# Attention kernels: batching the masked per-node maximum by groups of edge tiles and building one-hot blocks for eight tiles at once

A Trainium2 kernel in raw Bass, reviewed for correctness before it was run.

## The reference

~~~python
import numpy as np
import jax
import jax.numpy as jnp
def _softmax(x, axis=-1):
    return jax.nn.softmax(x, axis=axis)
def _gelu(x):
    return jax.nn.gelu(x, approximate=True)
def _silu(x):
    return jax.nn.silu(x)
def _sigmoid(x):
    return jax.nn.sigmoid(x)
def _layernorm(x, axis=-1, eps=1e-05):
    m = jnp.mean(x, axis=axis, keepdims=True)
    v = jnp.var(x, axis=axis, keepdims=True)
    return (x - m) / jnp.sqrt(v + eps)
def _scatter_add(tgt, idx, src, axis=0):
    return tgt.at[idx].add(src)
def _segment_sum(src, seg, n):
    return jax.ops.segment_sum(src, seg, n)
kernel_name = 'mk_gnn_preln_d4_gnn_r8_a1b998'
def setup_inputs(seed: int=0):
    np.random.seed(seed)
    _w = jnp.asarray
    def _rec_inputs():
        import jax
        import jax.numpy as jnp
        _gk = jax.random.key(seed)
        x = -0.0002117 + 1 * jax.random.normal(jax.random.fold_in(_gk, 1), (6250, 256), jnp.float32)
        src = jax.random.randint(jax.random.fold_in(_gk, 2), (100000,), 0, 6250, jnp.int32)
        dst = jax.random.randint(jax.random.fold_in(_gk, 3), (100000,), 0, 6250, jnp.int32)
        _o = jnp.argsort(dst, stable=True)
        src = src[_o]
        dst = dst[_o]
        edge_type_11 = jax.random.randint(jax.random.fold_in(_gk, 13), (100000,), 0, 11, jnp.int32)
        edge_type_8 = jax.random.randint(jax.random.fold_in(_gk, 14), (100000,), 0, 8, jnp.int32)
        return (x, src, dst, edge_type_11, edge_type_8)
    x, src, dst, edge_type_11, edge_type_8 = _rec_inputs()
    def _L0_gnn_setup():
        import jax, jax.numpy as jnp
        import numpy as np
        NUM_NODES = 12500
        HIDDEN = 256
        NUM_EDGES = 200000
        def _sage_conv(x, edge_index, w_l, w_r, b):
            src, dst = (edge_index[0], edge_index[1])
            n = x.shape[0]
            nbr_sum = jax.ops.segment_sum(x[src], dst, num_segments=n)
            deg = jax.ops.segment_sum(jnp.ones((src.shape[0],), x.dtype), dst, num_segments=n)
            nbr_mean = nbr_sum / jnp.maximum(deg, 1.0)[:, None]
            return nbr_mean @ w_l.T + x @ w_r.T + b
        key = jax.random.key(seed)
        ks = jax.random.split(key, 8)
        def glorot(k, shape):
            lim = float(np.sqrt(6.0 / (shape[0] + shape[1])))
            return jax.random.uniform(k, shape, jnp.float32, -lim, lim)
        return {'node_features': jax.random.normal(ks[0], (NUM_NODES, HIDDEN), jnp.float32), 'w1_l': glorot(ks[1], (HIDDEN, HIDDEN)), 'w1_r': glorot(ks[2], (HIDDEN, HIDDEN)), 'b1': jnp.zeros((HIDDEN,), jnp.float32), 'w2_l': glorot(ks[3], (HIDDEN, HIDDEN)), 'w2_r': glorot(ks[4], (HIDDEN, HIDDEN)), 'b2': jnp.zeros((HIDDEN,), jnp.float32), 'edge_index': jax.random.randint(ks[5], (2, NUM_EDGES), 0, NUM_NODES, jnp.int64)}
    _L0_gnn_all = _L0_gnn_setup()
    _L0_gnn_in = {k: v for k, v in _L0_gnn_all.items() if k in ('w1_l', 'w1_r', 'b1', 'w2_l', 'w2_r', 'b2')}
    del _L0_gnn_all
    def _L1_gnn_setup():
        import jax, jax.numpy as jnp
        import numpy as np
        N, E, R, H, D = (3750, 37500, 8, 8, 32)
        IN_F = 256
        NEG_SLOPE = 0.2
        key = jax.random.key(seed)
        k = jax.random.split(key, 6)
        x = jax.random.normal(k[0], (N, IN_F), dtype=jnp.float32)
        W = jax.random.normal(k[1], (R, H * D, IN_F), dtype=jnp.float32) * 0.05
        attn_src = jax.random.normal(k[2], (H, D), dtype=jnp.float32) * 0.1
        attn_dst = jax.random.normal(k[3], (H, D), dtype=jnp.float32) * 0.1
        edge_index = jax.random.randint(k[4], (2, E), 0, N, dtype=jnp.int64) if jax.config.read('jax_enable_x64') else jax.random.randint(k[4], (2, E), 0, N, dtype=jnp.int32)
        edge_type = jax.random.randint(k[5], (E,), 0, R, dtype=edge_index.dtype)
        return dict(x=x, W=W, attn_src=attn_src, attn_dst=attn_dst, edge_index=edge_index, edge_type=edge_type)
    _L1_gnn_all = _L1_gnn_setup()
    _L1_gnn_in = {k: v for k, v in _L1_gnn_all.items() if k in ('W', 'attn_src', 'attn_dst')}
    del _L1_gnn_all
    def _L2_gnn_setup():
        import jax, jax.numpy as jnp
        import numpy as np
        N = 12500
        E = 400000
        D_IN = 256
        D_OUT = 256
        NUM_REL = 10
        key = jax.random.key(seed)
        k1, k2, k3, k4, k5, k6 = jax.random.split(key, 6)
        x = jax.random.normal(k1, (N, D_IN), dtype=jnp.float32)
        edge_index = jax.random.randint(k2, (2, E), 0, N, dtype=jnp.int64)
        rel = jax.random.randint(k3, (E,), 0, NUM_REL + 1, dtype=jnp.int64)
        stdv = 1.0 / np.sqrt(D_OUT)
        weight = jax.random.uniform(k4, (D_IN, D_OUT), dtype=jnp.float32, minval=-stdv, maxval=stdv)
        bias = jax.random.uniform(k5, (D_OUT,), dtype=jnp.float32, minval=-stdv, maxval=stdv)
        alpha = jax.random.normal(k6, (NUM_REL + 1, 1), dtype=jnp.float32)
        alpha = alpha.at[0].set(0.0)
        return {'x': x, 'edge_index': edge_index, 'rel': rel, 'weight': weight, 'bias': bias, 'alpha': alpha}
    _L2_gnn_all = _L2_gnn_setup()
    _L2_gnn_in = {k: v for k, v in _L2_gnn_all.items() if k in ('weight', 'bias', 'alpha')}
    del _L2_gnn_all
    def _L3_gnn_setup():
        import jax, jax.numpy as jnp
        import numpy as np
        N_NODES = 12500
        N_EDGES = 200000
        IN_DIM = 256
        HID = 64
        HEADS = 2
        OUT_DIM = 256
        NEG_SLOPE = 0.2
        key = jax.random.key(seed)
        ks = jax.random.split(key, 10)
        feat = jax.random.normal(ks[0], (N_NODES, IN_DIM), dtype=jnp.float32)
        src = jax.random.randint(ks[1], (N_EDGES,), 0, N_NODES)
        dst = jax.random.randint(ks[2], (N_EDGES,), 0, N_NODES)
        W = jax.random.normal(ks[3], (IN_DIM, HEADS * HID), dtype=jnp.float32) * 0.05
        attn_l = jax.random.normal(ks[4], (HEADS, HID), dtype=jnp.float32) * 0.05
        attn_r = jax.random.normal(ks[5], (HEADS, HID), dtype=jnp.float32) * 0.05
        gat_bias = jnp.zeros((HEADS * HID,), dtype=jnp.float32)
        lin_W = jax.random.normal(ks[6], (HEADS * HID, OUT_DIM), dtype=jnp.float32) * 0.05
        lin_b = jnp.zeros((OUT_DIM,), dtype=jnp.float32)
        return {'feat': feat, 'src': src, 'dst': dst, 'W': W, 'attn_l': attn_l, 'attn_r': attn_r, 'gat_bias': gat_bias, 'lin_W': lin_W, 'lin_b': lin_b}
    _L3_gnn_all = _L3_gnn_setup()
    _L3_gnn_in = {k: v for k, v in _L3_gnn_all.items() if k in ('W', 'attn_l', 'attn_r', 'gat_bias', 'lin_W', 'lin_b')}
    del _L3_gnn_all
    return {'x': x, 'src': src, 'dst': dst, 'edge_type_11': edge_type_11, 'edge_type_8': edge_type_8, 'L0_gnn_w1_l': _L0_gnn_in['w1_l'], 'L0_gnn_w1_r': _L0_gnn_in['w1_r'], 'L0_gnn_b1': _L0_gnn_in['b1'], 'L0_gnn_w2_l': _L0_gnn_in['w2_l'], 'L0_gnn_w2_r': _L0_gnn_in['w2_r'], 'L0_gnn_b2': _L0_gnn_in['b2'], 'L1_gnn_W': _L1_gnn_in['W'], 'L1_gnn_attn_src': _L1_gnn_in['attn_src'], 'L1_gnn_attn_dst': _L1_gnn_in['attn_dst'], 'L2_gnn_weight': _L2_gnn_in['weight'], 'L2_gnn_bias': _L2_gnn_in['bias'], 'L2_gnn_alpha': _L2_gnn_in['alpha'], 'L3_gnn_W': _L3_gnn_in['W'], 'L3_gnn_attn_l': _L3_gnn_in['attn_l'], 'L3_gnn_attn_r': _L3_gnn_in['attn_r'], 'L3_gnn_gat_bias': _L3_gnn_in['gat_bias'], 'L3_gnn_lin_W': _L3_gnn_in['lin_W'], 'L3_gnn_lin_b': _L3_gnn_in['lin_b']}
def reference(x, src, dst, edge_type_11, edge_type_8, L0_gnn_w1_l, L0_gnn_w1_r, L0_gnn_b1, L0_gnn_w2_l, L0_gnn_w2_r, L0_gnn_b2, L1_gnn_W, L1_gnn_attn_src, L1_gnn_attn_dst, L2_gnn_weight, L2_gnn_bias, L2_gnn_alpha, L3_gnn_W, L3_gnn_attn_l, L3_gnn_attn_r, L3_gnn_gat_bias, L3_gnn_lin_W, L3_gnn_lin_b):
    import jax
    import jax.numpy as jnp
    def _L0_gnn_ref(node_features, w1_l, w1_r, b1, w2_l, w2_r, b2, edge_index):
        import jax, jax.numpy as jnp
        import numpy as np
        NUM_NODES = 12500
        HIDDEN = 256
        NUM_EDGES = 200000
        def _sage_conv(x, edge_index, w_l, w_r, b):
            src, dst = (edge_index[0], edge_index[1])
            n = x.shape[0]
            nbr_sum = jax.ops.segment_sum(x[src], dst, num_segments=n)
            deg = jax.ops.segment_sum(jnp.ones((src.shape[0],), x.dtype), dst, num_segments=n)
            nbr_mean = nbr_sum / jnp.maximum(deg, 1.0)[:, None]
            return nbr_mean @ w_l.T + x @ w_r.T + b
        h = _sage_conv(node_features, edge_index, w1_l, w1_r, b1)
        h = jax.nn.relu(h)
        out = _sage_conv(h, edge_index, w2_l, w2_r, b2)
        return out
    def _L1_gnn_ref(x, W, attn_src, attn_dst, edge_index, edge_type):
        import jax, jax.numpy as jnp
        import numpy as np
        N, E, R, H, D = (3750, 37500, 8, 8, 32)
        IN_F = 256
        NEG_SLOPE = 0.2
        n = x.shape[0]
        r = W.shape[0]
        h, d = attn_src.shape
        h_all = jnp.einsum('nf,rof->rno', x, W).reshape(r, n, h, d)
        src, dst = (edge_index[0], edge_index[1])
        h_src = h_all[edge_type, src]
        h_dst = h_all[edge_type, dst]
        scores = jnp.einsum('ehd,hd->eh', h_src, attn_src) + jnp.einsum('ehd,hd->eh', h_dst, attn_dst)
        scores = jnp.where(scores > 0, scores, NEG_SLOPE * scores)
        amax = jnp.maximum(jax.ops.segment_max(scores, dst, num_segments=n), 0.0)
        w = jnp.exp(scores - amax[dst])
        denom = jax.ops.segment_sum(w, dst, num_segments=n) + 1e-12
        w = w / denom[dst]
        msg = h_src * w[..., None]
        out = jax.ops.segment_sum(msg, dst, num_segments=n)
        return out.reshape(n, h * d)
    def _L2_gnn_ref(x, edge_index, rel, weight, bias, alpha):
        import jax, jax.numpy as jnp
        import numpy as np
        N = 12500
        E = 400000
        D_IN = 256
        D_OUT = 256
        NUM_REL = 10
        w = alpha[rel, 0]
        support = x @ weight
        row, col = (edge_index[0], edge_index[1])
        out = jax.ops.segment_sum(w[:, None] * support[col], row, num_segments=x.shape[0])
        out = out + jax.ops.segment_sum(w[:, None] * support[row], col, num_segments=x.shape[0])
        return out + bias
    def _L3_gnn_ref(feat, src, dst, W, attn_l, attn_r, gat_bias, lin_W, lin_b):
        import jax, jax.numpy as jnp
        import numpy as np
        N_NODES = 12500
        N_EDGES = 200000
        IN_DIM = 256
        HID = 64
        HEADS = 2
        OUT_DIM = 256
        NEG_SLOPE = 0.2
        N = feat.shape[0]
        H, D = attn_l.shape
        h = (feat @ W).reshape(N, H, D)
        el = jnp.sum(h * attn_l[None], axis=-1)
        er = jnp.sum(h * attn_r[None], axis=-1)
        e = jax.nn.leaky_relu(el[src] + er[dst], NEG_SLOPE)
        m = jax.ops.segment_max(e, dst, num_segments=N)
        ee = jnp.exp(e - m[dst])
        s = jax.ops.segment_sum(ee, dst, num_segments=N)
        alpha = ee / s[dst]
        out = jax.ops.segment_sum(alpha[:, :, None] * h[src], dst, num_segments=N)
        out = out + gat_bias.reshape(1, H, D)
        out = jax.nn.relu(out.reshape(N, H * D))
        return jax.nn.relu(out @ lin_W + lin_b)
    edge_index = jnp.stack([src, dst])
    h = jnp.maximum(_layernorm(x, axis=-1), 0.0)
    x = x + _L0_gnn_ref(h, L0_gnn_w1_l, L0_gnn_w1_r, L0_gnn_b1, L0_gnn_w2_l, L0_gnn_w2_r, L0_gnn_b2, edge_index)
    h = jnp.maximum(_layernorm(x, axis=-1), 0.0)
    x = x + _L1_gnn_ref(h, L1_gnn_W, L1_gnn_attn_src, L1_gnn_attn_dst, edge_index, edge_type_8)
    h = jnp.maximum(_layernorm(x, axis=-1), 0.0)
    x = x + _L2_gnn_ref(h, edge_index, edge_type_11, L2_gnn_weight, L2_gnn_bias, L2_gnn_alpha)
    h = jnp.maximum(_layernorm(x, axis=-1), 0.0)
    x = x + _L3_gnn_ref(h, src, dst, L3_gnn_W, L3_gnn_attn_l, L3_gnn_attn_r, L3_gnn_gat_bias, L3_gnn_lin_W, L3_gnn_lin_b)
    return x
_drawn_inputs = setup_inputs
def setup_inputs(seed=0):
    import zlib
    import numpy as np
    out = dict(_drawn_inputs(seed))
    spreads = {'L0_gnn_b1': (0.0, 0.1),
     'L0_gnn_b2': (0.0, 0.1),
     'L3_gnn_gat_bias': (0.0, 0.8),
     'L3_gnn_lin_b': (0.0, 0.686)}
    factors = {'L1_gnn_attn_src': 2.861,
     'L1_gnn_attn_dst': 3.577,
     'L2_gnn_bias': 8.0,
     'L3_gnn_W': 3.541,
     'L3_gnn_attn_l': 8.0,
     'L3_gnn_attn_r': 8.0,
     'L3_gnn_lin_W': 2.897}
    for name, (base, spread) in spreads.items():
        noise = np.random.default_rng([zlib.crc32(name.encode()), seed]).standard_normal(out[name].shape)
        drawn = base * np.exp(spread * noise) if base else spread * noise
        out[name] = jnp.asarray(drawn.astype(out[name].dtype))
    for name, factor in factors.items():
        out[name] = (out[name] * factor).astype(out[name].dtype)
    return out
~~~

## The kernel before

This version passed the check below.

Parts that the change does not touch are left out, as marked.

~~~python
import math
from contextlib import ExitStack, contextmanager
import concourse.bass as bass
from concourse import mybir
F32 = mybir.dt.float32
BF16 = mybir.dt.bfloat16
I32 = mybir.dt.int32
ALU = mybir.AluOpType
ACT = mybir.ActivationFunctionType
AX_X = mybir.AxisListType.X
P = 128
N, D, E = 6250, 256, 100000
NB = -(-N // P)
NPAD = NB * P
LAST = N - (NB - 1) * P
EC = E // P
EREST = E - EC * P
CE = EC + 1
G = 8
RING = 2 * G
T = -(-(E // P + NB) // RING) * RING
NIT = T // RING
NH = T // G
U = 7
NI = NB // U
# ... lines 26 to 29 left out
BITS = P.bit_length()
ACCW = D + H1
NEG = 1e30
EPS = 1e-5
SCAT_HALVES = ((0, 6), (6, 11))
SG = 11
NSG = EC // SG
class Box:
# ... lines 38 to 46 left out
    def sb(self, name, shape, dt=F32):
        return self.stack.enter_context(self.nc.sbuf_tensor(f"{self.tag}_{name}", shape, dt))
    def ps(self, name, shape, dt=F32):
        return self.stack.enter_context(self.nc.psum_tensor(f"{self.tag}_{name}", shape, dt))
    def sem(self, name):
        self.sems.append(self.nc.alloc_semaphore(f"{self.tag}_{name}"))
# ... lines 53 to 77 left out
def sort_edges(nc, c, ends, t8_d, t11_d, alpha_d, rec_d, pads_d, todo_d, by_dst, by_src):
    with Box(nc, "so") as box:
# ... lines 80 to 121 left out
        with nc.Block() as block:
            @block.sync
            def _(sp):
                sp.wait_ge(filled, 1)
                sources = ((ends[0], raw[0]), (ends[1], raw[1]), (t8_d, t8), (t11_d, t11))
                for d, s in sources:
                    sp.dma_start(s[:, 0:EC], d[0:EC * P].rearrange("(p c) -> p c", p=P)).then_inc(loaded, 16)
                    sp.dma_start(s[0:EREST, EC:CE], d[EC * P:E].rearrange("(p c) -> p c", c=1)).then_inc(loaded, 16)
                sp.dma_start(alpha[:, :], alpha_d.rearrange("r o -> o r").broadcast_to([P, R11])).then_inc(loaded, 16)
                for d in (rec_d, pads_d):
                    sp.dma_start(d.rearrange("(p t) f -> p t f", p=P), pads[:, :, :]).then_inc(padded, 16)
# ... lines 133 to 140 left out
            def _(pool):
                pool.iota(tile_no[:, :], pattern=[[1, T]], base=0, channel_multiplier=0,
                          allow_small_or_imprecise_dtypes=True).then_inc(iota_made, 1)
                pool.iota(spare[:, :], pattern=[[P, T]], base=P * T - EC * P, channel_multiplier=1).then_inc(iota_made, 1)
                pool.wait_ge(padded, 32)
                with nc.gpsimd.Fori(0, NSG) as g:
# ... lines 147 to 182 left out
            def _(dve):
# ... lines 184 to 197 left out
                dve.wait_ge(loaded, 16 * 9)
                def place(k, records, order):
                    nc.vector.tensor_scalar(bucket_i[:, :], raw[k][:, :], 7, None, ALU.arith_shift_right)
                    nc.vector.tensor_copy(records[:, :, 0], raw[1 - k][:, :])
# ... lines 202 to 243 left out
                def row(out, lanes, a, b):
                    nc.vector.scalar_tensor_tensor(out=out, in0=posi[0:lanes, a:b], scalar=float(T),
                                                   in1=slot_t[0:lanes, a:b], op0=ALU.mult, op1=ALU.add)
                def tile_buckets(k, order):
                    dve.wait_ge(end_summed, k + 1)
                    nc.vector.tensor_copy(endT[:, :], ps_end[:, :])
# ... lines 250 to 293 left out
class Consts:
    pass
def gather_sum(nc, tag, c, order, index, table, acc, width, weighted=False, count=False, clear=True):
    cols = width + (1 if count else 0)
    with Box(nc, tag) as box:
# ... lines 299 to 309 left out
        with nc.Block() as block:
# ... lines 311 to 330 left out
            def _(pe):
                pe.sem_inc(summed, RING)
                with nc.tensor.Fori(0, NIT) as g:
                    for u in range(RING):
                        if u % G == 0:
                            pe.wait_ge(landed[u // G], g * (16 * G) + 16 * G)
                        pe.wait_ge(hot_made, g * RING + (u + 1))
                        pe.wait_ge(added, g * RING + (u + 1))
                        nc.tensor.matmul(part[u % 4][:, 0:cols], hot[:, u, :], rows[:, u, 0:cols],
                                         start=True, stop=True).then_inc(summed, 1)
            @block.vector
            def _(dve):
# ... lines 343 to 348 left out
                def one_hots(tile0, h):
                    for u in range(h * G, h * G + G):
                        t = tile0 + (u - h * G)
                        nc.vector.tensor_scalar(hot[:, u, :], c.iota[:, :], order.local[:, bass.ds(t, 1)],
                                                order.weight[:, bass.ds(t, 1)] if weighted else None,
                                                ALU.is_equal, ALU.mult if weighted else ALU.bypass).then_inc(hot_made, 1)
                one_hots(0, 0)
                with nc.vector.Fori(0, NIT) as g:
# ... lines 357 to 413 left out
def transpose_weights(nc, tag, c, pairs, raw=None):
    with Box(nc, tag) as box:
        raw = raw or [box.sb(f"raw{k}", [P, w_d.shape[0] // P, w_d.shape[1]]) for k, (w_d, _) in enumerate(pairs)]
        turned = [box.ps(f"turned{k}", [P, 512]) for k in range(2)]
        loaded, turns, copied = box.sem("loaded"), box.sem("turned"), box.sem("copied")
        blocks = [(raw[k][:, oc, fc * P:(fc + 1) * P], wT[:, fc, oc * P:(oc + 1) * P])
# ... lines 420 to 438 left out
def project(nc, tag, c, sources, weights, cols, finish, before=None, load=None):
    chunks = sum(n for _, n, _ in sources)
    with Box(nc, tag) as box:
        stage = box.sb("stage", [P, 4, chunks * P])
        turned_sb = box.sb("turned_sb", [P, 4, chunks * P])
        turned = [box.ps(f"turned{k}", [P, 512]) for k in range(2)]
        result = [box.ps(f"result{k}", [P, 512]) for k in range(2)]
        ready, staged, turns, copied, product, finished, got = (
            box.sem(n) for n in ("ready", "staged", "turned", "copied", "product", "finished", "got"))
        with nc.Block() as block:
# ... lines 449 to 453 left out
            def _(act):
                act.wait_ge(ready, 1)
                with nc.scalar.Fori(0, NI) as i:
                    for u in range(U):
# ... lines 458 to 460 left out
                        for k, (src, n, scale) in enumerate(sources):
                            a = src[:, bass.ds(b, 1), 0:n * P].rearrange("p o d -> p (o d)")
                            last = nc.scalar.activation(stage[:, u % 4, at:at + n * P], a, ACT.Copy,
                                                        scale=1.0 if scale is None else scale[:, bass.ds(b, 1)])
                            last.then_inc(staged, 1)
                            at += n * P
            @block.tensor
            def _(pe):
                def turn(b, u):
                    pe.wait_ge(staged, b * len(sources) + len(sources))
                    pe.wait_ge(copied, b + (U if u == 0 else U - 1))
                    for k in range(chunks):
                        last = nc.tensor.transpose(turned[u % 2][:, k * P:(k + 1) * P],
                                                   stage[:, u % 4, k * P:(k + 1) * P], c.ident[:, :])
                    last.then_inc(turns, 1)
                pe.wait_ge(ready, 1)
                with nc.tensor.Fori(0, NI) as i:
                    turn(i * U, 0)
                    for u in range(U):
# ... lines 480 to 484 left out
                        for k in range(chunks):
                            last = nc.tensor.matmul(result[u % 2][:, 0:cols], turned_sb[:, u % 4, k * P:(k + 1) * P],
                                                    weights[k], start=(k == 0), stop=(k == chunks - 1))
                        last.then_inc(product, 1)
            @block.vector
            def _(dve):
# ... lines 491 to 508 left out
def flat(ap):
    return ap.rearrange("p o d -> p (o d)")
def buckets_of(nc, engine, order, tile, n=G):
    _, values = nc.values_load_multi_w_load_instructions(
        order.tile_bucket[0:1, bass.ds(tile, n)], engines=[engine], min_val=0, max_val=NB - 1,
        skip_runtime_bounds_check_because="a count of buckets, clipped to NB - 1 where it is made")
    return values
# ... lines 516 to 523 left out
def attention_max(nc, tag, c, order, index, table, H, R, dst_scores, score, top, x, x_d, later=None):
    with Box(nc, tag) as box:
        src = box.sb("src", [P, 4, G, H])
        hot = box.sb("hot", [P, 2, G, P], BF16)
        hotT = box.sb("hotT", [P, G, P])
        typed = box.sb("typed", [P, G, R])
        picked = box.sb("picked", [P, G, R, H])
        s = box.sb("s", [P, G, H])
        rest = box.sb("rest", [P, G, H])
        rows = 3 * H + 2 * BITS
        parts = box.sb("parts", [P, G, rows], BF16)
        partsT = box.sb("partsT", [rows, G * P], BF16)
        pick = box.sb("pick", [P, H, rows], BF16)
        pickT = box.sb("pickT", [rows, H * P], BF16)
        head_diff = box.sb("head_diff", [P, H, 3, H])
        node = box.sb("node", [P, 1], I32)
        bit = box.sb("bit", [P, BITS], I32)
        node_bits = box.sb("node_bits", [P, 1, BITS], I32)
        local = box.sb("local", [P, G], I32)
        edge_bits = box.sb("edge_bits", [P, G, BITS], I32)
        tile_top = box.sb("tile_top", [P, G, H])
        idx = box.sb("idx", [P, 4, G], I32)
        todo = box.sb("todo", [P, 2, G, 5], I32)
        ps_hot = box.ps("ps_hot", [P, G, P], BF16)
        ps_dst = box.ps("ps_dst", [P, 512])
        ps_parts = box.ps("ps_parts", [P, G * P], BF16)[0:rows, :]
        big = [box.ps(f"big{k}", [P, H * P]) for k in range(2)]
        names = ("ready", "held", "staged", "hot_made", "hot_turned", "hot_copied", "dst_spread", "scored",
                 "parts_turned", "parts_copied", "masked", "reduced", "topped", "indices_made", "pick_made", "x_stored")
        (ready, held, staged, hot_made, hot_turned, hot_copied, dst_spread, scored, parts_turned, parts_copied,
         masked, reduced, topped, indices_made, pick_made, x_stored) = (box.sem(n) for n in names)
        landed = [box.sem(f"landed{h}") for h in range(4)]
        fed = [box.sem(f"fed{h}") for h in range(2)]
        scattered = [box.sem(f"scattered{h}") for h in range(2)]
        with nc.Block() as block:
            @block.sync
            def _(sp):
                sp.dma_start(x_d.rearrange("(b p) d -> p b d", p=P), x[:, :, :]).then_inc(x_stored, 16)
                def feed(k, h):
                    sp.dma_start(todo[:, h, :, :], later[0][:, bass.ds(k * G, G), :]).then_inc(fed[h], 16)
                def feed_ahead(g, hh):
                    k = g * 4 + hh
                    if there(k + 2):
                        sp.wait_ge(scattered[hh % 2], g * (32 * G) + 16 * G * (hh // 2 + 1))
                        feed(k + 2, hh % 2)
# ... lines 569 to 576 left out
            def _(pool):
                pool.iota(head_diff[:, :, :, :], pattern=[[-1, H], [0, 3], [1, H]], base=0, channel_multiplier=0,
                          allow_small_or_imprecise_dtypes=True).then_inc(indices_made, 1)
                pool.iota(node[:, :], pattern=[[0, 1]], base=0, channel_multiplier=1).then_inc(indices_made, 1)
                pool.wait_ge(ready, 1)
                def gather(g, hh):
# ... lines 583 to 591 left out
                        for u in range(G):
                            pool.indirect_dma_start(
                                out=later[1], out_offset=bass.IndirectOffsetOnAxis(ap=todo[:, h, u, 4:5], axis=0),
                                in_=todo[:, h, u, 0:4], in_offset=None).then_inc(scattered[h], 16)
                each_half(nc.gpsimd, gather)
            @block.scalar
            def _(act):
                act.wait_ge(parts_turned, 1)
                nc.scalar.copy(pickT[:, :], ps_parts[:, 0:H * P]).then_inc(parts_copied, 1)
                act.wait_ge(ready, 1)
                def stage_indices(k, h):
                    nc.scalar.copy(idx[:, h, :], index[:, bass.ds(k * G, G)]).then_inc(staged, 1)
                def copy_hots(k):
                    act.wait_ge(hot_turned, k + 1)
                    wait_past(act, dst_spread, k)
                    nc.scalar.copy(hotT[:, :, :], ps_hot[:, :, :]).then_inc(hot_copied, 1)
                def copy_parts(k):
                    act.wait_ge(parts_turned, k + 2)
                    wait_past(act, masked, k * G)
                    nc.scalar.copy(partsT[:, :], ps_parts[:, :]).then_inc(parts_copied, 1)
                for k in range(3):
                    stage_indices(k, k)
                copy_hots(0)
                copy_hots(1)
                copy_parts(0)
                def step(g, hh):
                    k = g * 4 + hh
                    if there(k + 3):
                        act.wait_ge(scored, k + 4)
                        stage_indices(k + 3, (hh + 3) % 4)
                    if there(k + 2):
                        copy_hots(k + 2)
                    if there(k + 1):
                        copy_parts(k + 1)
                each_half(nc.scalar, step)
            @block.tensor
            def _(pe):
                pe.wait_ge(pick_made, 1)
                for hd in range(H):
                    last = nc.tensor.transpose(ps_parts[:, hd * P:(hd + 1) * P], pick[:, hd, :], c.identb[:, :])
                last.then_inc(parts_turned, 1)
                pe.wait_ge(ready, 1)
                def turn_hots(k, h):
                    pe.wait_ge(hot_made, k + 1)
                    wait_past(pe, hot_copied, k)
                    for u in range(G):
                        last = nc.tensor.transpose(ps_hot[:, u, :], hot[:, h, u, :], c.identb[:, :])
                    last.then_inc(hot_turned, 1)
                def spread(k):
                    buckets = buckets_of(nc, mybir.EngineType.PE, order, k * G)
                    pe.wait_ge(hot_copied, k + 1)
                    pe.wait_ge(scored, k + 4)
                    for u in range(G):
                        last = nc.tensor.matmul(ps_dst[:, u * R * H:(u + 1) * R * H], hotT[:, u, :],
                                                flat(dst_scores[:, bass.ds(buckets[u], 1), :]), start=True, stop=True)
                    last.then_inc(dst_spread, 1)
                def turn_parts(k):
                    pe.wait_ge(scored, k + 5)
                    hold(pe, parts_copied, k + 1, held)
                    for u in range(G):
                        last = nc.tensor.transpose(ps_parts[:, u * P:(u + 1) * P], parts[:, u, :], c.identb[:, :])
                    last.then_inc(parts_turned, 1)
                def mask_scores(k):
                    pe.wait_ge(parts_copied, k + 2)
                    for u in range(G):
                        pe.wait_ge(reduced, k * G + (u + 1))
                        for hd in range(H):
                            last = nc.tensor.matmul(big[u % 2][:, hd * P:(hd + 1) * P], pickT[:, hd * P:(hd + 1) * P],
                                                    partsT[:, u * P:(u + 1) * P], start=True, stop=True)
                        last.then_inc(masked, 1)
                for k in range(2):
                    turn_hots(k, k)
                    spread(k)
                turn_parts(0)
                def step(g, hh):
                    k = g * 4 + hh
                    if there(k + 2):
                        turn_hots(k + 2, hh % 2)
                    mask_scores(k)
                    if there(k + 2):
                        spread(k + 2)
                    if there(k + 1):
                        turn_parts(k + 1)
                each_half(nc.tensor, step)
            @block.vector
            def _(dve):
                dve.wait_ge(indices_made, 2)
                for i in range(BITS):
                    nc.vector.memset(bit[:, i:i + 1], 1 << i)
                dve.drain()
                nc.vector.tensor_scalar(pick[:, :, 0:3 * H].rearrange("p h (a x) -> p h a x", a=3),
                                        head_diff[:, :, :, :], 0.0, None, ALU.is_equal)
                nc.vector.tensor_tensor(node_bits[:, 0, :], node[:, 0:1].broadcast_to([P, BITS]), bit[:, :], ALU.bitwise_and)
                dve.drain()
                lacks = node_bits[:, :, :].broadcast_to([P, H, BITS])
                nc.vector.tensor_scalar(pick[:, :, 3 * H:3 * H + BITS], lacks, 0.0, None, ALU.is_equal)
                nc.vector.tensor_scalar(pick[:, :, 3 * H + BITS:rows], lacks, 0.0, None, ALU.is_gt)
                dve.drain().then_inc(pick_made, 1)
                dve.sem_inc(scored, 4)
                dve.sem_inc(reduced, 2)
                dve.sem_inc(topped, 1)
                dve.drain().then_inc(ready, 1)
                def one_hots(k, h):
                    for u in range(G):
                        last = nc.vector.tensor_scalar(hot[:, h, u, :], c.iota[:, :],
                                                       order.local[:, bass.ds(k * G + u, 1)], None, ALU.is_equal)
                    last.then_inc(hot_made, 1)
                def score_half(k, slot, landed_at):
                    if R > 1:
                        nc.vector.tensor_tensor(
                            typed[:, :, :], order.type8[:, bass.ds(k * G, G)].rearrange("p (u o) -> p u o", o=1).broadcast_to([P, G, R]),
                            c.iota[:, 0:R].rearrange("p (o r) -> p o r", o=1).broadcast_to([P, G, R]), ALU.is_equal)
                        dve.drain()
                    nc.vector.tensor_scalar(local[:, :], order.local[:, bass.ds(k * G, G)], 1.0, None, ALU.mult)
                    dve.drain()
                    nc.vector.tensor_tensor(edge_bits[:, :, :], local[:, :].rearrange("p (u o) -> p u o", o=1).broadcast_to([P, G, BITS]),
                                            bit[:, :].rearrange("p (o i) -> p o i", o=1).broadcast_to([P, G, BITS]), ALU.bitwise_and)
                    dve.wait_ge(dst_spread, k + 1)
                    if R > 1:
                        nc.vector.tensor_tensor(
                            picked[:, :, :, :], ps_dst[:, 0:G * R * H].rearrange("p (u r h) -> p u r h", u=G, r=R),
                            typed[:, :, :].rearrange("p u (r o) -> p u r o", o=1).broadcast_to([P, G, R, H]), ALU.mult)
                        dve.drain()
                        nc.vector.reduce_sum(s[:, :, :], picked[:, :, :, :].rearrange("p u r h -> p u h r"), AX_X)
                        dve.drain()
                    dve.wait_ge(landed[slot], landed_at)
                    near = s[:, :, :] if R > 1 else ps_dst[:, 0:G * H].rearrange("p (u h) -> p u h", u=G)
                    nc.vector.tensor_tensor(s[:, :, :], near, src[:, slot, :, :], ALU.add)
                    dve.drain()
                    out = score[:, bass.ds(k * G, G), :]
# ... lines 722 to 725 left out
                    high, middle, low = (parts[:, :, i * H:(i + 1) * H] for i in range(3))
                    nc.vector.tensor_scalar(high, out, 1.0, None, ALU.mult)
                    nc.vector.tensor_scalar(parts[:, :, 3 * H:3 * H + BITS], edge_bits[:, :, :], 0.0, -NEG, ALU.is_gt, ALU.mult)
                    nc.vector.tensor_scalar(parts[:, :, 3 * H + BITS:rows], edge_bits[:, :, :], 0.0, -NEG, ALU.is_equal, ALU.mult)
                    dve.drain()
                    nc.vector.tensor_tensor(rest[:, :, :], out, high, ALU.subtract)
                    dve.drain()
                    nc.vector.tensor_copy(middle, rest[:, :, :])
                    dve.drain()
                    nc.vector.tensor_tensor(low, rest[:, :, :], middle, ALU.subtract)
                    dve.drain().then_inc(scored, 1)
                one_hots(0, 0)
                one_hots(1, 1)
                score_half(0, 0, 16 * G)
                one_hots(2, 0)
                score_half(1, 1, 16 * G)
                def step(g, hh):
                    k = g * 4 + hh
                    for u in range(G):
                        dve.wait_ge(masked, k * G + (u + 1))
                        nc.vector.reduce_max(tile_top[:, u, :], big[u % 2][:, :].rearrange("p (h e) -> p h e", h=H),
                                             AX_X).then_inc(reduced, 1)
                    if there(k + 3):
                        one_hots(k + 3, (hh + 3) % 2)
                    buckets = buckets_of(nc, mybir.EngineType.DVE, order, k * G)
                    dve.wait_ge(reduced, k * G + (G + 2))
                    for u in range(G):
                        dve.wait_ge(topped, k * G + (u + 1))
                        a = flat(top[:, bass.ds(buckets[u], 1), :])
                        nc.vector.tensor_tensor(a, a, tile_top[:, u, :], ALU.max).then_inc(topped, 1)
                    if there(k + 2):
                        score_half(k + 2, (hh + 2) % 4, g * (16 * G) + ((hh + 2) // 4 + 1) * 16 * G)
                each_half(nc.vector, step)
def attention_sum(nc, tag, c, order, index, table, width, H, score, top, acc, x):
    cols = width + H
    with Box(nc, tag) as box:
        room = x[:, :, :].rearrange("p b d -> p (b d)")
        rows = room[:, 0:4 * G * ACCW].rearrange("p (u c) -> p u c", c=ACCW)
        hot = room[:, 4 * G * ACCW:4 * G * (ACCW + P)].rearrange("p (u n) -> p u n", n=P)
        hotT = box.sb("hotT", [P, G, P], BF16)
        near = box.sb("near", [P, G, H])
        below = box.sb("below", [P, 2, G, H])
        idx = box.sb("idx", [P, 4, G], I32)
        ps_hot = box.ps("ps_hot", [P, G, P])
        ps_top = box.ps("ps_top", [P, 512])
        part = [box.ps(f"part{k}", [P, 512]) for k in range(4)]
        names = ("ready", "held", "staged", "hot_made", "hot_turned", "hot_copied", "top_spread", "lowered", "weighed",
                 "messages", "summed", "added")
        (ready, held, staged, hot_made, hot_turned, hot_copied, top_spread, lowered, weighed, messages, summed,
         added) = (box.sem(n) for n in names)
        landed = [box.sem(f"landed{h}") for h in range(4)]
        with nc.Block() as block:
# ... lines 778 to 791 left out
            def _(act):
                act.wait_ge(ready, 1)
                def stage_indices(k, slot):
                    nc.scalar.copy(idx[:, slot, :], index[:, bass.ds(k * G, G)]).then_inc(staged, 1)
                def weigh(k, slot):
                    act.wait_ge(hot_turned, k + 1)
                    wait_past(act, top_spread, k)
                    nc.scalar.copy(hotT[:, :, :], ps_hot[:, :, :]).then_inc(hot_copied, 1)
                    act.wait_ge(lowered, k + 1)
                    act.wait_ge(summed, k * G + G)
                    nc.scalar.activation(rows[:, slot * G:slot * G + G, width:cols], below[:, slot % 2, :, :],
                                         ACT.Exp).then_inc(weighed, 1)
                for k in range(3):
# ... lines 805 to 816 left out
            def _(pe):
                pe.wait_ge(ready, 1)
                pe.sem_inc(summed, 4 * G)
                def turn_hots(k, slot):
                    pe.wait_ge(hot_made, k + 1)
                    wait_past(pe, hot_copied, k)
                    for u in range(G):
                        last = nc.tensor.transpose(ps_hot[:, u, :], hot[:, slot * G + u, :], c.ident[:, :])
                    last.then_inc(hot_turned, 1)
                def spread(k):
                    buckets = buckets_of(nc, mybir.EngineType.PE, order, k * G)
                    pe.wait_ge(hot_copied, k + 1)
                    wait_past(pe, lowered, k)
                    for u in range(G):
                        last = nc.tensor.matmul(ps_top[:, u * 3 * H:(u + 1) * 3 * H], hotT[:, u, :],
                                                flat(top[:, bass.ds(buckets[u], 1), :]), start=True, stop=True)
                    last.then_inc(top_spread, 1)
                for k in range(2):
                    turn_hots(k, k)
                    spread(k)
                def step(g, hh):
                    k = g * 4 + hh
                    if there(k + 2):
                        turn_hots(k + 2, (hh + 2) % 4)
                    for u in range(G):
                        if u % 4 == 0:
                            pe.wait_ge(messages, k * 2 + (u // 4 + 1))
                        pe.wait_ge(added, k * G + (u + 1))
                        nc.tensor.matmul(part[u % 4][:, 0:cols], hot[:, hh * G + u, :], rows[:, hh * G + u, 0:cols],
                                         start=True, stop=True).then_inc(summed, 1)
                    if there(k + 2):
                        spread(k + 2)
                each_half(nc.tensor, step)
            @block.vector
            def _(dve):
                nc.vector.memset(acc[:, :, :], 0.0)
                dve.sem_inc(added, 4)
                dve.drain().then_inc(ready, 1)
                def one_hots(k, slot):
                    for u in range(G):
                        last = nc.vector.tensor_scalar(hot[:, slot * G + u, :], c.iota[:, :],
                                                       order.local[:, bass.ds(k * G + u, 1)], None, ALU.is_equal)
                    last.then_inc(hot_made, 1)
                def lower(k, h):
                    dve.wait_ge(top_spread, k + 1)
                    nc.vector.reduce_sum(near[:, :, :], ps_top[:, 0:G * 3 * H].rearrange("p (u a h) -> p u h a", u=G, a=3), AX_X)
                    dve.drain()
                    nc.vector.tensor_tensor(below[:, h, :, :], score[:, bass.ds(k * G, G), :], near[:, :, :], ALU.subtract)
                    dve.drain()
                    nc.vector.tensor_scalar(below[:, h, :, :], below[:, h, :, :], 0.0, None, ALU.min).then_inc(lowered, 1)
                def weigh_rows(k, slot, u0, landed_at):
                    dve.wait_ge(landed[slot], landed_at)
                    dve.wait_ge(weighed, k + 1)
                    u = slot * G + u0
                    m = rows[:, u:u + 4, 0:width].rearrange("p u (h d) -> p u h d", h=H)
                    w = rows[:, u:u + 4, width:cols].rearrange("p u (h o) -> p u h o", o=1)
                    nc.vector.tensor_tensor(m, m, w.broadcast_to([P, 4, H, width // H]), ALU.mult).then_inc(messages, 1)
                for k in range(3):
                    one_hots(k, k)
                lower(0, 0)
                lower(1, 1)
                for u0 in range(0, G, 4):
                    weigh_rows(0, 0, u0, 16 * G)
                def step(g, hh):
                    k = g * 4 + hh
                    buckets = buckets_of(nc, mybir.EngineType.DVE, order, k * G)
                    def add(u0):
                        for u in range(u0, u0 + 4):
# ... lines 885 to 932 left out
def sage(nc, tag, c, x, h, acc, own_d, wl_d, wr_d, b_d, residual):
    with Box(nc, tag) as box:
# ... lines 935 to 938 left out
        def before(dve):
# ... lines 940 to 944 left out
            c.rdeg_made = True
        def finish(dve, b, ps):
            if not residual:
                out = flat(h[:, bass.ds(b, 1), :])
                nc.vector.tensor_tensor(out, ps, bias[:, :], ALU.add)
                dve.drain()
                return nc.vector.tensor_scalar(out, out, 0.0, None, ALU.max)
            out = flat(x[:, bass.ds(b, 1), :])
            nc.vector.tensor_tensor(out, out, ps, ALU.add)
            dve.drain()
            return nc.vector.tensor_tensor(out, out, bias[:, :], ALU.add)
        project(nc, tag + "p", c, [(acc, 2, c.rdeg), (h, 2, None)],
                [wlT[:, 0, :], wlT[:, 1, :], wrT[:, 0, :], wrT[:, 1, :]], D, finish, before=before,
                load=[(bias[:, :], b_d.rearrange("(o d) -> o d", o=1).broadcast_to([P, D])),
                      (h[:, :, :], own_d.rearrange("(b p) d -> p b d", p=P))])
def fold_attention(nc, tag, c, lhs, attn_ds, heads, width, dst):
    blocks, rels = heads * width // P, len(lhs[0])
    with Box(nc, tag) as box:
# ... lines 963 to 965 left out
        spread = box.sb("spread", [P, blocks, 2, heads])
        folded = [box.ps(f"folded{k}", [P, 512]) for k in range(len(lhs))]
        made, loaded, ready, done = (box.sem(n) for n in ("made", "loaded", "ready", "done"))
        with nc.Block() as block:
            @block.gpsimd
            def _(pool):
                pool.iota(offset[:, :, :], pattern=[[P, blocks], [-width, heads]], base=0, channel_multiplier=1,
                          allow_small_or_imprecise_dtypes=True).then_inc(made, 1)
            @block.sync
# ... lines 975 to 1001 left out
            def _(pe):
                pe.wait_ge(ready, 1)
                for fc in range(len(lhs)):
                    for r in range(rels):
                        at = r * 2 * heads
                        for k in range(blocks):
                            last = nc.tensor.matmul(folded[fc][:, at:at + 2 * heads], lhs[fc][r][k],
                                                    spread[:, k, :, :].rearrange("p s h -> p (s h)"),
                                                    start=(k == 0), stop=(k == blocks - 1))
                last.then_inc(done, 1)
def relation_tables(nc, tag, c, h, wT, scoreT, rows_d, src_scores, dst_scores):
    RH = R8 * H1
    with Box(nc, tag) as box:
        stage = box.sb("stage", [P, 4, D])
        turned_sb = box.sb("turned_sb", [P, 4, D])
        out = box.sb("out", [P, 2, R8 * D])
        turned = [box.ps(f"turned{k}", [P, 512]) for k in range(2)]
        result = [box.ps(f"result{k}", [P, 512]) for k in range(5)]
        ready, staged, turns, copied, made_a, made_v, product = (
            box.sem(n) for n in ("ready", "staged", "turned", "copied", "made_a", "made_v", "product"))
        stored, slots_free = box.sem("stored"), box.sem("slots_free")
        with nc.Block() as block:
# ... lines 1024 to 1050 left out
            def _(pe):
                def turn(b, u):
                    pe.wait_ge(staged, b + 1)
                    pe.wait_ge(copied, b + (U if u == 0 else U - 1))
                    for k in range(2):
                        last = nc.tensor.transpose(turned[u % 2][:, k * P:(k + 1) * P],
                                                   stage[:, u % 4, k * P:(k + 1) * P], c.ident[:, :])
                    last.then_inc(turns, 1)
                pe.wait_ge(ready, 1)
                with nc.tensor.Fori(0, NI) as i:
                    turn(i * U, 0)
                    for u in range(U):
# ... lines 1063 to 1066 left out
                        for j in range(5):
# ... lines 1068 to 1073 left out
                            for k in range(2):
                                last = nc.tensor.matmul(result[j][:, 0:n], turned_sb[:, u % 4, k * P:(k + 1) * P],
                                                        w[:, k, :], start=(k == 0), stop=(k == 1))
                            last.then_inc(product, 1)
            @block.vector
            def _(dve):
# ... lines 1080 to 1119 left out
def layer1(nc, c, a, x, acc, order):
    rows_d = nc.dram_tensor("l1_rows", [NPAD, R8 * D], F32).ap()
    src_d = nc.dram_tensor("l1_src", [NPAD, R8 * H1], F32).ap()
# ... lines 1123 to 1158 left out
def layer2(nc, c, a, x, acc, by_dst, by_src):
    support_d = nc.dram_tensor("support", [NPAD, D], F32).ap()
# ... lines 1161 to 1183 left out
def layer3(nc, c, a, x, acc, order):
    rows_d = nc.dram_tensor("l3_rows", [NPAD, F3], F32).ap()
    src_d = nc.dram_tensor("l3_src", [NPAD, H3], F32).ap()
    with Box(nc, "l3") as box:
# ... lines 1188 to 1231 left out
        relu = box.sb("relu", [P, 2, D])
        def finish(dve, b, ps):
            r = relu[:, 0, :]
            nc.vector.tensor_tensor(r, ps, lin_b[:, :], ALU.add)
# ... lines 1236 to 1240 left out
def build(nc, a, out_d, layers=4):
    c = Consts()
    c.x_d = nc.dram_tensor("x_parked", [NPAD, D], F32).ap()
    with Box(nc, "k") as top:
# ... lines 1245 to 1256 left out
        rec_dst_d = nc.dram_tensor("rec_dst", [P * T, 4], I32).ap()
        c.rec_src_d = nc.dram_tensor("rec_src", [P * T + (T - EC) * P, 4], I32).ap()
        c.todo_d = nc.dram_tensor("todo", [P, T, 5], I32).ap()
# ... lines 1260 to 1264 left out
        h0_d = nc.dram_tensor("h0", [NPAD, D], F32).ap()
        h1_d = nc.dram_tensor("h1", [NPAD, D], F32).ap()
# ... lines 1267 to 1285 left out
_INS = ['x', 'src', 'dst', 'edge_type_11', 'edge_type_8', 'L0_gnn_w1_l', 'L0_gnn_w1_r', 'L0_gnn_b1', 'L0_gnn_w2_l',
        'L0_gnn_w2_r', 'L0_gnn_b2', 'L1_gnn_W', 'L1_gnn_attn_src', 'L1_gnn_attn_dst', 'L2_gnn_weight', 'L2_gnn_bias',
        'L2_gnn_alpha', 'L3_gnn_W', 'L3_gnn_attn_l', 'L3_gnn_attn_r', 'L3_gnn_gat_bias', 'L3_gnn_lin_W', 'L3_gnn_lin_b']
_OUTS = [((N, D), 'float32')]
LAYERS = 4
def kernel(**inputs):
# ... lines 1292 to 1297 left out
    for name in _INS:
        a = _np.ascontiguousarray(inputs[name])
        arrays[f"in_{name}_dram"] = a
        args[name] = nc.dram_tensor(f"in_{name}_dram", a.shape, _mybir.dt.from_np(a.dtype), kind="ExternalInput").ap()
    out = nc.dram_tensor("out_0_dram", _OUTS[0][0], _mybir.dt.from_np(_np.dtype(_OUTS[0][1])), kind="ExternalOutput").ap()
# ... lines 1303 to 1306 left out
~~~

## The change

The vector engine issues many short instructions in the two attention passes, and each pays a fixed cost. The change builds the one-hot matrices of all eight tiles of a half with a single broadcast comparison, in both `attention_max` and `attention_sum`. In `attention_max` it also packs `together = H1 // H` tiles into each PSUM buffer, so that one `reduce_max` always covers eight (tile, head) blocks. The eight-head layer keeps one tile per buffer, while a two-head layer goes from eight reductions per half to two. The `masked` and `reduced` counts are rescaled from `G` to `groups` per half.

~~~diff
--- before.py
+++ after.py
@@ -546,9 +546,11 @@
         todo = box.sb("todo", [P, 2, G, 5], I32)
         ps_hot = box.ps("ps_hot", [P, G, P], BF16)
         ps_dst = box.ps("ps_dst", [P, 512])
         ps_parts = box.ps("ps_parts", [P, G * P], BF16)[0:rows, :]
-        big = [box.ps(f"big{k}", [P, H * P]) for k in range(2)]
+        together = H1 // H
+        groups = G // together
+        big = [box.ps(f"big{k}", [P, together * H * P]) for k in range(2)]
         names = ("ready", "held", "staged", "hot_made", "hot_turned", "hot_copied", "dst_spread", "scored",
                  "parts_turned", "parts_copied", "masked", "reduced", "topped", "indices_made", "pick_made", "x_stored")
         (ready, held, staged, hot_made, hot_turned, hot_copied, dst_spread, scored, parts_turned, parts_copied,
          masked, reduced, topped, indices_made, pick_made, x_stored) = (box.sem(n) for n in names)
@@ -606,9 +608,9 @@
                     wait_past(act, dst_spread, k)
                     nc.scalar.copy(hotT[:, :, :], ps_hot[:, :, :]).then_inc(hot_copied, 1)
                 def copy_parts(k):
                     act.wait_ge(parts_turned, k + 2)
-                    wait_past(act, masked, k * G)
+                    wait_past(act, masked, k * groups)
                     nc.scalar.copy(partsT[:, :], ps_parts[:, :]).then_inc(parts_copied, 1)
                 for k in range(3):
                     stage_indices(k, k)
                 copy_hots(0)
@@ -652,12 +654,13 @@
                         last = nc.tensor.transpose(ps_parts[:, u * P:(u + 1) * P], parts[:, u, :], c.identb[:, :])
                     last.then_inc(parts_turned, 1)
                 def mask_scores(k):
                     pe.wait_ge(parts_copied, k + 2)
-                    for u in range(G):
-                        pe.wait_ge(reduced, k * G + (u + 1))
-                        for hd in range(H):
-                            last = nc.tensor.matmul(big[u % 2][:, hd * P:(hd + 1) * P], pickT[:, hd * P:(hd + 1) * P],
+                    for i in range(groups):
+                        pe.wait_ge(reduced, k * groups + (i + 1))
+                        for n in range(together * H):
+                            u, hd = i * together + n // H, n % H
+                            last = nc.tensor.matmul(big[i % 2][:, n * P:(n + 1) * P], pickT[:, hd * P:(hd + 1) * P],
                                                     partsT[:, u * P:(u + 1) * P], start=True, stop=True)
                         last.then_inc(masked, 1)
                 for k in range(2):
                     turn_hots(k, k)
@@ -691,12 +694,12 @@
                 dve.sem_inc(reduced, 2)
                 dve.sem_inc(topped, 1)
                 dve.drain().then_inc(ready, 1)
                 def one_hots(k, h):
-                    for u in range(G):
-                        last = nc.vector.tensor_scalar(hot[:, h, u, :], c.iota[:, :],
-                                                       order.local[:, bass.ds(k * G + u, 1)], None, ALU.is_equal)
-                    last.then_inc(hot_made, 1)
+                    nc.vector.tensor_tensor(
+                        hot[:, h, :, :], c.iota[:, :].rearrange("p (o n) -> p o n", o=1).broadcast_to([P, G, P]),
+                        order.local[:, bass.ds(k * G, G)].rearrange("p (u o) -> p u o", o=1).broadcast_to([P, G, P]),
+                        ALU.is_equal).then_inc(hot_made, 1)
                 def score_half(k, slot, landed_at):
                     if R > 1:
                         nc.vector.tensor_tensor(
                             typed[:, :, :], order.type8[:, bass.ds(k * G, G)].rearrange("p (u o) -> p u o", o=1).broadcast_to([P, G, R]),
@@ -740,16 +743,16 @@
                 one_hots(2, 0)
                 score_half(1, 1, 16 * G)
                 def step(g, hh):
                     k = g * 4 + hh
-                    for u in range(G):
-                        dve.wait_ge(masked, k * G + (u + 1))
-                        nc.vector.reduce_max(tile_top[:, u, :], big[u % 2][:, :].rearrange("p (h e) -> p h e", h=H),
-                                             AX_X).then_inc(reduced, 1)
+                    for i in range(groups):
+                        dve.wait_ge(masked, k * groups + (i + 1))
+                        nc.vector.reduce_max(tile_top[:, i * together:(i + 1) * together, :].rearrange("p u h -> p (u h)"),
+                                             big[i % 2][:, :].rearrange("p (n e) -> p n e", e=P), AX_X).then_inc(reduced, 1)
                     if there(k + 3):
                         one_hots(k + 3, (hh + 3) % 2)
                     buckets = buckets_of(nc, mybir.EngineType.DVE, order, k * G)
-                    dve.wait_ge(reduced, k * G + (G + 2))
+                    dve.wait_ge(reduced, k * groups + (groups + 2))
                     for u in range(G):
                         dve.wait_ge(topped, k * G + (u + 1))
                         a = flat(top[:, bass.ds(buckets[u], 1), :])
                         nc.vector.tensor_tensor(a, a, tile_top[:, u, :], ALU.max).then_inc(topped, 1)
@@ -852,12 +855,12 @@
                 nc.vector.memset(acc[:, :, :], 0.0)
                 dve.sem_inc(added, 4)
                 dve.drain().then_inc(ready, 1)
                 def one_hots(k, slot):
-                    for u in range(G):
-                        last = nc.vector.tensor_scalar(hot[:, slot * G + u, :], c.iota[:, :],
-                                                       order.local[:, bass.ds(k * G + u, 1)], None, ALU.is_equal)
-                    last.then_inc(hot_made, 1)
+                    nc.vector.tensor_tensor(
+                        hot[:, slot * G:slot * G + G, :], c.iota[:, :].rearrange("p (o n) -> p o n", o=1).broadcast_to([P, G, P]),
+                        order.local[:, bass.ds(k * G, G)].rearrange("p (u o) -> p u o", o=1).broadcast_to([P, G, P]),
+                        ALU.is_equal).then_inc(hot_made, 1)
                 def lower(k, h):
                     dve.wait_ge(top_spread, k + 1)
                     nc.vector.reduce_sum(near[:, :, :], ps_top[:, 0:G * 3 * H].rearrange("p (u a h) -> p u h a", u=G, a=3), AX_X)
                     dve.drain()
~~~

## The check

The check is the build for the chip, then a run in the instruction-level simulator with its race detector on. The run must end, and the outputs must be finite and agree with the reference within bounds. The ways it can end:

A. it passes
B. a data race: two accesses to the same memory (SBUF, PSUM or DRAM) that nothing orders, a PSUM bank conflict among them
C. a semaphore race: a wait that different increments can meet, or an increment or clear that is not ordered with a wait and can change what the wait sees
D. deadlock or hang: instructions wait on each other for ever, whether the build finds the cycle, the simulator stops, or the run times out
E. NaN or inf turns up in an output or on the way
F. wrong values: finite, but they differ from the reference by more than the check allows
G. a read of memory that was never written or still holds another tile's data, or an access out of bounds
H. the build refuses the kernel: no space, an operand or instruction that the hardware rules do not allow, or a check of the builder such as low-precision accumulation
I. the chip stops the program with an error

## The review, before the run

The real change in schedule is for the two-head call. With `G = 8`, `H = 8` gives `together = 1`, `groups = 8`, which is the old schedule. `H = 2` gives `together = 4`, `groups = 2`. The numbers below are for the latter.

**PSUM space and banks.** `big` is now `[P, 1024]` fp32 for either H, so 4 KiB or two banks each. `ps_hot`, `ps_dst` and `ps_parts` take one bank each, which makes seven of eight. The eight-head call already used this layout. Each matmul writes 128 fp32 columns, so no output crosses a bank. Each is a lone `start=True, stop=True`, so clearing the bank's written bits loses no sum. The two `big` buffers share no bank.

**`reduced`.** It starts at 2 through `dve.sem_inc(reduced, 2)`. Global group j = k·groups + i waits for j+1, so groups 0..j-2 are reduced. `groups` is even, so `i % 2` equals j mod 2 and j-2 is the previous user of that buffer. After half k the value is 2 + (k+1)·groups, exactly what `k * groups + (groups + 2)` asks before `tile_top` is read.

**`masked`.** There is one increment per group, on the last of eight matmuls. DVE waits for `k * groups + (i + 1)`. ACT's `copy_parts(k)` waits for `k * groups`, meaning all of half k-1, before it overwrites `partsT`. All visible users were rescaled.

**Looser coupling.** Formerly PE could not finish `mask_scores(k)` until DVE had begun reducing half k. With two groups it needs only the reductions of half k-1, so PE may run ahead. What follows has its own waits:
- `spread(k + 2)` waits for `scored` at k+6, so `score_half(k + 1)` is done.
- `turn_parts(k + 1)` also waits for `scored` at k+6.
- `turn_hots` waits for `hot_made` and `hot_copied`.

No cycle appears: for k=0 both groups pass at once, and k=1 needs 3 and 4, which DVE's first step supplies.

**Reuse of `hot` in `attention_max`.** `one_hots(k + 3)` overwrites the slot of k+1. DVE has first waited for `masked` of half k, which PE issues after `turn_hots(k + 2)`. This still holds with fewer groups.

**Reuse of `hot` in `attention_sum`.** The eight old instructions had no wait between them. The single one stands behind the same waits, and its completion now covers the whole block.

**`tile_top`.** The last reader of tile 7 and the next half's writer are both on DVE, in order. This pair existed before. Tiles 0..6 are complete by the `topped` chain.

**Indices.** `u = i * together + n // H`, `hd = n % H`, and the output flattens `p u h -> p (u h)` contiguously, so block n lands at (u, hd). For `H = 8` this gives u = i, hd = n. Input `[P, 8, 128]` reduces to output `[P, 8]` in both calls.

**The broadcast comparison.** `typed` already compares a dynamically sliced `[P, G]` operand with broadcast `c.iota` through `is_equal`. `order.local[:, bass.ds(k * G, G)]` is already sliced that way in `score_half`. Both inputs start at partition 0, so the Trainium skill's page "VectorE: DVE Perf Modes" gives no hang over mismatched start quadrants. Values are small integers compared for equality, so 0 and 1 are exact in bf16 and fp32. No memory is newly read.

**Least trust.** The least certain place is the set of omitted lines in `attention_max`. `score_half` must wait for `parts_turned` before rewriting `parts`, since `dst_spread` alone precedes `turn_parts(k + 1)`. The old code needed that wait too, and its count does not depend on `groups`. An omitted wait on `masked` or `reduced` still scaled by `G` would hang. The gather's natural pacing is `staged` and `scored`, with `scored` preset to 4 for the four `src` slots. PSUM held open by layer 3's outer box is a smaller unknown.

Chances: A 90%, B 3%, C 1%, D 2%, E 0.5%, F 1%, G 0.5%, H 1.5%, I 0.5%.

Forecast: A.

## The result

The version failed with a data race.

~~~text
RaceCondition: Single-core race (core 0)
WRITE(l3m_tile_top) without proper synchronization with prior op READ(l3m_tile_top) which is DVE instruction #15207, but this WRITE is only synchronized with DVE instructions through #15206.
Prior Instruction I-15821 : DVE TensorTensor out=[dt.float32@l3_top_set:R[DVE_tmp_15826][[98, 128], [1, 2]]] in=[dt.float32@l3_top_set:R[DVE_tmp_15826][[98, 128], [1, 2]], dt.float32@l3m_tile_top_set+14:[[16, 128], [1, 2]]] op=AluOpType.max  update:S[l3m_topped]++1
Current Instruction I-15831 : DVE TensorReduce wait:S[l3m_masked]>=208 out=[dt.float32@l3m_tile_top_set+8:[[16, 128], [1, 8]]] in=[dt.float32@l3m_big1_set:[[1024, 128], [128, 8], [1, 128]]] op=AluOpType.max axis=AxisListType.X  update:S[l3m_reduced]++1
~~~

## The repair

A later version passed the same check. Against the failing version:

~~~diff
--- before.py
+++ after.py
@@ -738,18 +738,19 @@
                     nc.vector.tensor_tensor(low, rest[:, :, :], middle, ALU.subtract)
                     dve.drain().then_inc(scored, 1)
                 one_hots(0, 0)
                 one_hots(1, 1)
                 score_half(0, 0, 16 * G)
                 one_hots(2, 0)
                 score_half(1, 1, 16 * G)
                 def step(g, hh):
                     k = g * 4 + hh
+                    dve.wait_ge(topped, k * G + 1)
                     for i in range(groups):
                         dve.wait_ge(masked, k * groups + (i + 1))
                         nc.vector.reduce_max(tile_top[:, i * together:(i + 1) * together, :].rearrange("p u h -> p (u h)"),
                                              big[i % 2][:, :].rearrange("p (n e) -> p n e", e=P), AX_X).then_inc(reduced, 1)
                     if there(k + 3):
                         one_hots(k + 3, (hh + 3) % 2)
                     buckets = buckets_of(nc, mybir.EngineType.DVE, order, k * G)
                     dve.wait_ge(reduced, k * groups + (groups + 2))
                     for u in range(G):
~~~

## Why

The fault is a write-after-read on `tile_top` between two vector-engine instructions that nothing orders in the two-head call.

**The two instructions.** The tag `l3m` and the row of 16 elements (`G * H` = 8·2) identify the call with `H = 2`, so `together = 4` and `groups = 2`. The prior instruction reads `l3m_tile_top_set+14`, which is tile u = 7. It is the last `ALU.max` of a half. The current instruction writes eight elements from +8, tiles 4..7, out of `big1`. It is the reduction with i = 1.

Its wait is `masked>=208`. From `dve.wait_ge(masked, k * groups + (i + 1))`, 2k + 2 = 208 gives k = 103. `T` is 830 rounded up to 832, so `NH` = 104 and this is the last half. The reader is then the u = 7 maximum of half 102.

**What orders them.** Maximum 7 waits for `topped` at k·G + 8. With the preset of 1, that covers maxima 0..6 of its own half. Nothing covers maximum 7 itself, which fits "synchronized with DVE instructions through #15206" against a reader numbered #15207.

The wait on `masked` reaches back through PE. PE issued that group after `pe.wait_ge(reduced, k * groups + (i + 1))`, which is 208. `reduced` is preset to 2, so 206 reductions are done. Those are exactly the two per half of halves 0..102, and all of them precede maximum 7 of half 102 in DVE order.

The first reduction of half 103 writes only tiles 0..3, whose readers the `topped` chain has finished. The second writes tile 7 and is reported.

**Why the version before passed.** With eight reductions per half, the write of tile 7 in half 103 waited for `masked` at 832. PE had therefore waited for `reduced` at 832, which is 830 reductions: 824 of earlier halves and six of half 103. Those six follow maximum 7 of half 102 in DVE order, so their completion covered it. Writes to tiles 2..6 were covered the same way, and tiles 0 and 1 by the `topped` chain.

The change made the number of reductions per half equal to the two-buffer lead. The last write of a half therefore no longer waits for any reduction of that half.

**Why only at the end.** In earlier steps `score_half(k + 2, ...)` runs between the maxima and the next reductions, and it holds several `dve.drain()` calls. It stands under `if there(k + 2):`. If `there` means "below `NH`" (its definition is not shown), step 102 skips it, and 102 to 103 is the only boundary with no drain. The reported trip agrees.

**The repair.** `dve.wait_ge(topped, k * G + 1)` stands before the reductions. One preset plus k·G maxima is exactly that count, so every maximum of the earlier halves, number 7 included, has completed before `tile_top` is written. At k = 0 the preset meets it, and later counts come from earlier DVE instructions, so it cannot lock.

This is a true completion wait, so it cures the hazard rather than hiding it. For `H = 8`, where `groups` is 8 and the old counts are unchanged, it is redundant.

The `one_hots` rewrites in both functions and the rescaled `copy_parts` wait have nothing to do with the fault. They and the larger `big` stand unchanged in the version that passed. A drain before the reductions should also order the pair (not run).

## On a chip

Harm is unlikely but not excluded: VectorE's queue is strictly in order, and the reduction with i = 0, eight blocks of 128 elements per partition, stands between the two-element read and the overwriting write. The Trainium skill's page "VectorE: DVE Perf Modes" measures stale data between adjacent dependent vector instructions and finds that one intervening instruction removes it, but that is read-after-write; nothing shown measures this write-after-read.

## The review in hindsight

The step that went wrong is: "The last reader of tile 7 and the next half's writer are both on DVE, in order. This pair existed before." It took program order on one engine as enough, and took the pair's age as proof that its ordering had survived. The same paragraph closed tiles 0..6 by the `topped` chain and so singled out tile 7 as the one left without a wait.

The review had already worked out the missing fact under "Looser coupling": "With two groups it needs only the reductions of half k-1". It then checked PE's next instructions against that loss, but not `tile_top`. Asking what used to order the pair gives the answer: `masked` back to `reduced`, which covered six reductions of the same half before and none now. The call of `score_half`, with its drains, stands visibly under `if there(k + 2):`, a sign that the last boundary may lack them.

The counts for `masked`, `reduced`, banks and indices were right. The repair left them alone.

## What to carry to other kernels

When a change merges several semaphore steps into one, recompute every ordering that came indirectly through that semaphore, including those for buffers the semaphore was not named for. If the steps per trip fall to the preset lead, a wait that trails by that lead no longer reaches any step of the same trip. Count reuse between two vector-engine compute instructions as ordered only where a wait or drain covers the last reader, and check the final trips, where guarded work with its drains drops out.
